# A change to a kernel

A Trainium2 kernel in Tile for eight cores. Each change is traced through the code before it is run; then its result is given, and at the end why.

## The inputs

From the reference program:

~~~python
kernel_name = 'mk_recurrent_d1_jaxref_r2_9564ea'
_drawn_inputs = setup_float32
def setup_float32(seed: int=0):
    np.random.seed(seed)
    _w = jnp.asarray
    def _L0_attn_setup():
        import jax, jax.numpy as jnp
        import numpy as np
        D_MODEL = 1024
        N_HEADS = 16
        HEAD_DIM = D_MODEL // N_HEADS
        SCALE = HEAD_DIM ** (-0.5)
        key = jax.random.key(0)
        ks = jax.random.split(key, 9)
        B, L, D = (4, 2048, D_MODEL)
        s = 1.0 / np.sqrt(D)
        inp = {'x': jax.random.normal(ks[0], (B, L, D), dtype=jnp.float32)}
        inp['Wq'] = jax.random.normal(ks[1], (D, D), dtype=jnp.float32) * s
        inp['bq'] = jnp.zeros((D,), dtype=jnp.float32)
        inp['Wk'] = jax.random.normal(ks[2], (D, D), dtype=jnp.float32) * s
        inp['bk'] = jnp.zeros((D,), dtype=jnp.float32)
        inp['Wv'] = jax.random.normal(ks[3], (D, D), dtype=jnp.float32) * s
        inp['bv'] = jnp.zeros((D,), dtype=jnp.float32)
        inp['Wo'] = jax.random.normal(ks[4], (D, D), dtype=jnp.float32) * s
        inp['bo'] = jnp.zeros((D,), dtype=jnp.float32)
        return inp
    _L0_attn_in = _L0_attn_setup()
    def _L0_ffn_setup():
        import jax, jax.numpy as jnp
        import numpy as np
        E = 8
        K = 2
        CAP = 256
        H = 1024
        F = 4096
        key = jax.random.key(0)
        ks = jax.random.split(key, 6)
        inp = {'hidden_states': jax.random.normal(ks[0], (2, 512, H), jnp.float32), 'router_w': jax.random.normal(ks[1], (E, H), jnp.float32) * (0.01 / np.sqrt(H)), 'w1': jax.random.normal(ks[2], (F, H), jnp.float32) * (1.0 / np.sqrt(H)), 'b1': jax.random.normal(ks[3], (F,), jnp.float32) * 0.01, 'w2': jax.random.normal(ks[4], (H, F), jnp.float32) * (1.0 / np.sqrt(F)), 'b2': jax.random.normal(ks[5], (H,), jnp.float32) * 0.01}
        return inp
    _L0_ffn_in = _L0_ffn_setup()
    _d = {'L0_attn_x': _L0_attn_in['x'], 'L0_attn_Wq': _L0_attn_in['Wq'], 'L0_attn_bq': _L0_attn_in['bq'], 'L0_attn_Wk': _L0_attn_in['Wk'], 'L0_attn_bk': _L0_attn_in['bk'], 'L0_attn_Wv': _L0_attn_in['Wv'], 'L0_attn_bv': _L0_attn_in['bv'], 'L0_attn_Wo': _L0_attn_in['Wo'], 'L0_attn_bo': _L0_attn_in['bo'], 'L0_ffn_router_w': _L0_ffn_in['router_w'], 'L0_ffn_w1': _L0_ffn_in['w1'], 'L0_ffn_b1': _L0_ffn_in['b1'], 'L0_ffn_w2': _L0_ffn_in['w2'], 'L0_ffn_b2': _L0_ffn_in['b2']}
    _x0 = _d['L0_attn_x']
    _d['L0_attn_x'] = jax.random.normal(jax.random.fold_in(jax.random.key(0), 1), (4, 1024, 1024), dtype=_x0.dtype)
    del _x0
    return _d
def setup_float32(seed=0):
    import zlib
    import numpy as np
    out = dict(_drawn_inputs(seed))
    spreads = {'L0_attn_bq': (0.0, 0.432),
     'L0_attn_bk': (0.0, 0.333),
     'L0_attn_bv': (0.0, 0.1),
     'L0_attn_bo': (0.0, 2.0)}
    factors = {'L0_ffn_b1': 8.0, 'L0_ffn_b2': 8.0}
    for name, (base, spread) in spreads.items():
        noise = np.random.default_rng([zlib.crc32(name.encode()), seed]).standard_normal(out[name].shape)
        drawn = base * np.exp(spread * noise) if base else spread * noise
        out[name] = jnp.asarray(drawn.astype(out[name].dtype))
    for name, factor in factors.items():
        out[name] = (out[name] * factor).astype(out[name].dtype)
    return out
def setup_inputs():
    return {k: jnp.asarray(v).astype(jnp.bfloat16) for k, v in setup_float32(0).items()}
~~~

## The kernel

This version passes the check below.

~~~python
import contextlib
import concourse.bass as bass
from concourse import mybir
from concourse.masks import make_identity, make_upper_triangular
ACT = mybir.ActivationFunctionType
ALU = mybir.AluOpType
AX = mybir.AxisListType
BF = mybir.dt.bfloat16
F32 = mybir.dt.float32
U32 = mybir.dt.uint32
I32 = mybir.dt.int32
ALL8 = ("core_a", "core_b", "hbm")
GROUPS = [list(range(8))]
NB = 4
D = 1024
CAP = 256.0
NT = 32
NQ = 4
NG = 2
H = 512
def input_shard_spec():
    return {
        "L0_attn_Wq": (ALL8, None),
        "L0_attn_Wk": (ALL8, None),
        "L0_attn_Wv": (ALL8, None),
        "L0_attn_Wo": ("hbm", None),
        "L0_attn_bq": (ALL8,),
        "L0_attn_bk": (ALL8,),
        "L0_attn_bv": (ALL8,),
        "L0_attn_bo": ("hbm",),
        "L0_ffn_w1": (ALL8, None),
        "L0_ffn_b1": (ALL8,),
        "L0_ffn_w2": (None, ALL8),
        "L0_ffn_b2": ("hbm",),
    }
def kernel(tc, ins, outs):
    nc = tc.nc
    out = outs[0]
    x = ins["L0_attn_x"]
    xrows = x[:, :, :].rearrange("b l d -> (b l) d")
    xhalf = x[:, :, :].rearrange("b l (h d) -> (b l h) d", h=2)
    orows = out[:, :, :].rearrange("b l d -> (b l) d")
    pid_s = nc.sync.partition_id()
    kvd = nc.dram_tensor("kvd", [NB * D, 128], BF)
    TT = nc.vector.tensor_tensor
    TS = nc.vector.tensor_scalar
    STT = nc.vector.scalar_tensor_tensor
    COPY = nc.vector.tensor_copy
    MM = nc.tensor.matmul
    def after(inst, dep):
        tc.add_manual_dep(inst.ins, dep.ins.name, mybir.DependencyInfo(
            mybir.DependencyClass.Sync, mybir.DependencyReason.DATA), reason="pace")
        return inst
    with (
        tc.sbuf_pool(name="const", bufs=1) as cp,
        tc.sbuf_pool(name="big", bufs=1) as bp,
        tc.sbuf_pool(name="work", bufs=2) as wp,
        tc.psum_pool(name="ps", bufs=2) as pp,
        contextlib.ExitStack() as early,
        contextlib.ExitStack() as late,
        tc.manual_schedule(engines={mybir.EngineType.PE, mybir.EngineType.DVE,
                                    mybir.EngineType.Activation, mybir.EngineType.Pool}),
    ):
        ep = early.enter_context(tc.sbuf_pool(name="early", bufs=1))
        pid_v = nc.vector.partition_id()
        rwn = ep.tile([8, D], BF, name="rwn")
        nc.scalar.dma_start(out=rwn[:], in_=ins["L0_ffn_router_w"][:, :])
        wnat = {n: ep.tile([128, D], BF, name="n_" + n) for n in ("Wk", "Wv", "Wq")}
        nc.scalar.dma_start(out=wnat["Wk"][:], in_=ins["L0_attn_Wk"][:, :])
        xs = ep.tile([128, NB, D], BF, name="xs")
        for b in range(NB):
            nc.sync.dma_start(out=xs[:, b, :], in_=x[b, bass.ds(pid_s * 128, 128), :])
        nc.sync.dma_start(out=wnat["Wv"][:], in_=ins["L0_attn_Wv"][:, :])
        bias_b = cp.tile([128, 7], BF, name="bias_b")
        for i, n in enumerate(("bq", "bk", "bv")):
            nc.sync.dma_start(out=bias_b[:, i:i + 1], in_=ins["L0_attn_" + n][:].rearrange("(p o) -> p o", o=1))
        nc.sync.dma_start(
            out=bias_b[:, 3:7], in_=ins["L0_ffn_b1"][:].rearrange("(t p) -> p t", p=128),
            allow_slow_non_contiguous=True)
        w1n = ep.tile([128, 4, D], BF, name="w1n")
        w2n = ep.tile([128, 8, 512], BF, name="w2n")
        won = ep.tile([128, 4, D], BF, name="won")
        bob = cp.tile([128, H], BF, name="bob")
        b2b = cp.tile([128, H], BF, name="b2b")
        ident = cp.tile([128, 128], BF, name="ident")
        make_identity(nc, ident[:])
        ones = cp.tile([128, 128], BF, name="ones")
        nc.vector.memset(ones[:], 1.0)
        triu = ep.tile([128, 128], BF, name="triu")
        make_upper_triangular(nc, triu[:])
        trim = ep.tile([128, 128], BF, name="trim")
        nc.gpsimd.tensor_tensor(out=trim[:], in0=triu[:], in1=ones[:], op=ALU.subtract)
        iota = ep.tile([128, 128], BF, name="iota")
        nc.gpsimd.iota(iota[:], [[1, 128]], base=0, channel_multiplier=0, allow_small_or_imprecise_dtypes=True)
        iota8 = cp.tile([128, 8], F32, name="iota8")
        nc.gpsimd.iota(iota8[:], [[1, 8]], base=0, channel_multiplier=0, allow_small_or_imprecise_dtypes=True)
        iotp = cp.tile([128, 1], F32, name="iotp")
        nc.gpsimd.iota(iotp[:], [[0, 1]], base=0, channel_multiplier=1, allow_small_or_imprecise_dtypes=True)
        iott = ep.tile([128, NT], F32, name="iott")
        nc.gpsimd.iota(iott[:], [[1, NT]], base=0, channel_multiplier=0, allow_small_or_imprecise_dtypes=True)
        iotL = ep.tile([128, 4, 16], BF, name="iotL")
        nc.gpsimd.iota(iotL[:], [[0, 4], [1, 16]], base=1, channel_multiplier=0, allow_small_or_imprecise_dtypes=True)
        iotc = cp.tile([128, 4, 2], F32, name="iotc")
        nc.gpsimd.iota(iotc[:], [[0, 4], [1, 2]], base=0, channel_multiplier=0, allow_small_or_imprecise_dtypes=True)
        mhalf = cp.tile([128, 1], F32, name="mhalf")
        nc.vector.memset(mhalf[:], -0.5)
        onesf = cp.tile([128, H], BF, name="onesf")
        nc.vector.memset(onesf[:], 1.0)
        segm = ep.tile([128, 16, NT], BF, name="segm")
        nc.gpsimd.memset(segm[:], 1.0)
        nc.gpsimd.memset(segm[:, :, 0:1], 0.0)
        def blocks(ap, n=8):
            return [ap[:, k * 128:(k + 1) * 128] for k in range(n)]
        def evac(dst, src, eng):
            if eng == "A":
                return nc.scalar.copy(dst, src)
            if eng == "V":
                return COPY(out=dst, in_=src)
            n = dst.shape[1] // 2
            nc.scalar.copy(dst[:, :n], src[:, :n])
            return COPY(out=dst[:, n:], in_=src[:, n:])
        def transposed(srcs):
            ps = pp.tile([128, 8, 128], BF, name="tps", bufs=2)
            for j, s in enumerate(srcs):
                nc.tensor.transpose(ps[:, j, :], s, ident[:])
            return ps
        def transpose8(dst, srcs, eng):
            return evac(dst, transposed(srcs)[:], eng)
        fillers = []
        def fill(n=1):
            for _ in range(min(n, len(fillers))):
                fillers.pop(0)()
        def ln_part(xt, h, st6=None):
            if st6 is None:
                st6 = wp.tile([128, 2, 6], F32, name="st6")
            nc.vector.bn_stats(out=st6[:, h, :], in_=xt[:, h * 512:(h + 1) * 512])
            return st6
        def ln_stats(xt, stat, rstd, st6=None):
            if st6 is None:
                st6 = ln_part(xt, 0)
            ln_part(xt, 1, st6)
            nc.vector.bn_aggr(out=stat, in_=st6[:])
            TS(out=rstd, in0=stat[:, 1:2], scalar1=1e-5, scalar2=None, op0=ALU.add)
        def ln_rstd(rstd):
            nc.gpsimd.tensor_tensor(out=rstd, in0=rstd, in1=mhalf[:], op=ALU.pow)
        def ln_apply(xt, stat, rstd):
            xn = wp.tile([128, D], BF, name="xn")
            TS(out=xn[:], in0=xt, scalar1=stat[:, 0:1], scalar2=rstd, op0=ALU.subtract, op1=ALU.mult)
            return xn
        def exchange(dst, src, stream, **kw):
            with tc.collective(replica_groups=GROUPS, shared_outs=[dst], shared_ins=[],
                               sems=1, stream=stream) as cc:
                (recv,) = cc.sems
                inc = cc.remote_dma_broadcast_einops(dst, src, remote_sem=recv, **kw)
                return cc.wait_inc(recv, inc, acquire=[dst], acquire_for_writing=[])
        wT = {}
        def make_wT(n, eng):
            wT[n] = cp.tile([128, 8, 128], BF, name="T_" + n)
            return transpose8(wT[n][:], blocks(wnat[n]), eng)
        stat = ep.tile([128, NB, 2], F32, name="stat")
        rstd = ep.tile([128, NB], F32, name="rstd")
        lps = pp.tile([128, NB + 1, 8], F32, name="sm", bufs=1)
        rT = {}
        xnb = {}
        xT = {}
        def raw_T(b, eng):
            rT[b] = ep.tile([128, 8, 128], BF, name="rT", bufs=2)
            transpose8(rT[b][:], blocks(xs[:, b, :]), eng)
        def logits(b):
            for k in range(8):
                MM(lps[:, b, :], lhsT=rT[b][:, k, :], rhs=rwT[:, k, :], start=(k == 0), stop=(k == 7))
        def normalize(b):
            xnb[b] = ln_apply(xs[:, b, :], stat[:, b, :], rstd[:, b:b + 1])
        def xn_T(xn, eng):
            xo = wp.tile([128, 8, 128], BF, name="xo", bufs=3)
            return xo, transpose8(xo[:], blocks(xn), eng)
        def send_x(b, xo):
            xT[b] = bp.tile([128, 8, 8, 128], BF, name=f"xT{b}", tag="xT", bufs=4)
            exchange(xT[b][:], xo[:], "x", repeat="R p k t -> S p R k t")
        def own_stats(b, st6=None):
            ln_stats(xs[:, b, :], stat[:, b, :], rstd[:, b:b + 1], st6)
        own_stats(0)
        ln_rstd(rstd[:, 0:1])
        part = ln_part(xs[:, 1, :], 0)
        rwT = ep.tile([128, 8, 8], BF, name="rwT")
        rps = pp.tile([128, 8, 8], BF, name="tps", bufs=2)
        for k in range(8):
            nc.tensor.transpose(rps[:, k, :], rwn[:, k * 128:(k + 1) * 128], ident[:8, :8])
        nc.scalar.copy(rwT[:], rps[:])
        raw_T(0, "A")
        for k in range(8):
            MM(lps[:, NB, :], lhsT=ones[:], rhs=rwT[:, k, :], start=(k == 0), stop=(k == 7))
        raw_T(1, "A")
        normalize(0)
        own_stats(1, part)
        xo, _ = xn_T(xnb[0], "AV")
        send_x(0, xo)
        logits(0)
        ln_rstd(rstd[:, 1:2])
        own_stats(2)
        raw_T(2, "A")
        logits(1)
        ln_rstd(rstd[:, 2:3])
        own_stats(3)
        raw_T(3, "A")
        logits(2)
        ln_rstd(rstd[:, 3:4])
        normalize(1)
        logits(3)
        lraw = ep.tile([128, NB + 1, 8], F32, name="lraw")
        COPY(out=lraw[:], in_=lps[:])
        lg = ep.tile([128, NB, 8], F32, name="lg")
        top = ep.tile([128, NB, 8], F32, name="top")
        idx = ep.tile([128, NB, 8], U32, name="idx")
        pay = ep.tile([128, NB, 4], F32, name="pay")
        ex4 = ep.tile([128, NB, 8], F32, name="ex4")
        se = ep.tile([128, NB], F32, name="se")
        TT(out=lg[:], in0=lraw[:, NB:NB + 1, :].to_broadcast([128, NB, 8]),
           in1=stat[:, :, 0:1].to_broadcast([128, NB, 8]), op=ALU.mult)
        TT(out=lg[:], in0=lraw[:, 0:NB, :], in1=lg[:], op=ALU.subtract)
        TT(out=lg[:], in0=lg[:], in1=rstd[:].unsqueeze(2).to_broadcast([128, NB, 8]), op=ALU.mult)
        xo, _ = xn_T(xnb[1], "A")
        for b in range(NB):
            nc.vector.max(out=top[:, b, :], in_=lg[:, b, :])
        TT(out=ex4[:], in0=top[:], in1=top[:, :, 0:1].to_broadcast([128, NB, 8]), op=ALU.subtract)
        nc.scalar.activation(ex4[:], ex4[:], ACT.Exp)
        make_wT("Wk", "A")
        make_wT("Wv", "A")
        for b in range(NB):
            nc.vector.max_index(out=idx[:, b, :], in_max=top[:, b, :], in_values=lg[:, b, :])
        COPY(out=pay[:, :, 0:2], in_=idx[:, :, 0:2])
        nc.vector.tensor_reduce(out=se[:], in_=ex4[:], axis=AX.X, op=ALU.add)
        nc.vector.reciprocal(out=se[:], in_=se[:])
        TT(out=pay[:, :, 2:4], in0=ex4[:, :, 0:2], in1=se[:].unsqueeze(2).to_broadcast([128, NB, 2]), op=ALU.mult)
        pall = ep.tile([128, 8, NB, 4], F32, name="pall")
        exchange(pall[:], pay[:], "r", repeat="R p b v -> S p R b v")
        send_x(1, xo)
        bias = cp.tile([128, 7], F32, name="bias")
        COPY(out=bias[:], in_=bias_b[:])
        carry = cp.tile([128, NB], F32, name="carry")
        phk = {}
        kvs = {}
        def proj(w, xt, half):
            ps = pp.tile([128, 512], F32, name="mm", bufs=3)
            for k in range(8):
                MM(ps[:], lhsT=wT[w][:, k, :], rhs=xt[:, half * 4:half * 4 + 4, k, :],
                   start=(k == 0), stop=(k == 7))
            return ps
        def phi(ps, col, tag="ph"):
            ex = wp.tile([128, 512], BF, name="phe")
            nc.scalar.activation(ex[:], ps[:], ACT.Exp, bias=bias[:, col:col + 1])
            re = wp.tile([128, 512], BF, name="phr")
            act = nc.scalar.activation(re[:], ps[:], ACT.Relu, bias=bias[:, col:col + 1])
            ph = wp.tile([128, 512], BF, name=tag)
            STT(out=ph[:], in0=ex[:], scalar=1.0, in1=re[:], op0=ALU.min, op1=ALU.add)
            return ph, act
        psk = {}
        def k_proj(b, half):
            psk[b, half] = proj("Wk", xT[b], half)
        def k_phi(b, half):
            phk[b, half], act = phi(psk[b, half], 1)
            return act
        def k_half(b, half):
            k_proj(b, half)
            return k_phi(b, half)
        def v_half(b, half):
            v_proj(b, half)
            v_sum(b, half)
        psv = {}
        def v_proj(b, half):
            psv[b, half] = proj("Wv", xT[b], half)
        def v_sum(b, half, between=None):
            kv = ep.tile([128, H], F32, name="kv", bufs=2)
            STT(out=kv[:], in0=psv[b, half][:], scalar=bias[:, 2:3], in1=phk[b, half][:], op0=ALU.add, op1=ALU.mult,
                accum_out=carry[:, b:b + 1] if half == 0 else None)
            kvs[b, half] = ep.tile([128, H], BF, name="kvs", bufs=2)
            if between:
                between()
            nc.vector.tensor_tensor_scan(
                out=kvs[b, half][:], data0=onesf[:], data1=kv[:],
                initial=(0.0 if half == 0 else carry[:, b:b + 1]), op0=ALU.mult, op1=ALU.add)
        def kv_store(b, half):
            ps = pp.tile([128, 4, 128], BF, name="kps", bufs=1)
            for j in range(4):
                nc.tensor.transpose(ps[:, j, :], kvs[b, half][:, j * 128:(j + 1) * 128], ident[:])
            kvt = ep.tile([128, 4, 128], BF, name="kvt", bufs=2)
            nc.scalar.copy(kvt[:], ps[:])
            r0 = b * D + half * H
            nc.sync.dma_start(out=kvd[r0:r0 + H, :].rearrange("(j p) c -> p j c", p=128), in_=kvt[:])
        pe = ep.tile([128, 4, NT], F32, name="pe")
        COPY(out=pe[:].rearrange("p v (b r) -> p v b r", r=8), in_=pall[:].rearrange("p r b v -> p v b r"))
        oh = ep.tile([128, 16, NT], BF, name="oh")
        for j in range(2):
            TT(out=oh[:, j * 8:(j + 1) * 8, :], in0=iota8[:].unsqueeze(2).to_broadcast([128, 8, NT]),
               in1=pe[:, j, :].unsqueeze(1).to_broadcast([128, 8, NT]), op=ALU.is_equal)
        run = ep.tile([128, 16, NT], BF, name="run")
        nc.vector.tensor_tensor_scan(
            out=run[:].rearrange("p a t -> p (a t)"), data0=segm[:].rearrange("p a t -> p (a t)"),
            data1=oh[:].rearrange("p a t -> p (a t)"), initial=0.0, op0=ALU.mult, op1=ALU.add)
        ev1 = k_half(0, 0)
        for ft in range(4):
            after(nc.sync.dma_start(out=w1n[:, ft, :], in_=ins["L0_ffn_w1"][ft * 128:(ft + 1) * 128, :]), ev1)
        after(nc.sync.dma_start(out=wnat["Wq"][:], in_=ins["L0_attn_Wq"][:, :]), ev1)
        pos = pp.tile([128, 16, NT], F32, name="sm", bufs=1)
        MM(pos[:], lhsT=trim[:], rhs=oh[:], start=True, stop=False)
        MM(pos[:], lhsT=ones[:], rhs=run[:], start=False, stop=False)
        MM(pos[:, 8:16, :], lhsT=ones[:], rhs=run[:, 0:8, NT - 1:NT].to_broadcast([128, 8, NT]),
           start=False, stop=True)
        kp = ep.tile([128, 16, NT], BF, name="kp")
        STT(out=kp[:], in0=pos[:], scalar=CAP, in1=oh[:], op0=ALU.is_le, op1=ALU.mult)
        kj = ep.tile([128, 2, NT], F32, name="kj")
        nc.vector.tensor_reduce(
            out=kj[:], in_=kp[:].rearrange("p (j e) t -> p j t e", j=2), axis=AX.X, op=ALU.add)
        kept = ep.tile([128, NT], BF, name="kept")
        TT(out=kept[:], in0=kj[:, 0, :], in1=kj[:, 1, :], op=ALU.max)
        krun = ep.tile([128, NT], BF, name="krun")
        nc.vector.tensor_tensor_scan(
            out=krun[:], data0=onesf[:, :NT], data1=kept[:], initial=0.0, op0=ALU.mult, op1=ALU.add)
        v_proj(0, 0)
        pk = pp.tile([128, 2, NT], F32, name="sm", bufs=1)
        MM(pk[:, 0, :], lhsT=trim[:], rhs=kept[:], start=True, stop=False)
        MM(pk[:, 0, :], lhsT=ones[:], rhs=krun[:], start=False, stop=True)
        MM(pk[:, 1, :], lhsT=ones[:], rhs=kept[:], start=True, stop=True)
        si = ep.tile([128, 3, NT], I32, name="si")
        STT(out=si[:, 0, :], in0=pk[:, 0, :], scalar=127.0, in1=kept[:], op0=ALU.add, op1=ALU.mult)
        TS(out=si[:, 1, :], in0=si[:, 0, :], scalar1=127, scalar2=None, op0=ALU.bitwise_and)
        TS(out=si[:, 2, :], in0=si[:, 0, :], scalar1=7, scalar2=None, op0=ALU.arith_shift_right)
        def mine(ap):
            return ap.rearrange("p (b r) -> p b r", r=8)[:, :, bass.ds(pid_v, 1)]
        hif = ep.tile([128, NB, 1], F32, name="hif")
        COPY(out=hif[:], in_=mine(si[:, 1, :]))
        lof = ep.tile([128, NB, 1], F32, name="lof")
        COPY(out=lof[:], in_=mine(si[:, 2, :]))
        til = ep.tile([128, NB, 1], F32, name="til")
        TS(out=til[:], in0=mine(iott[:]), scalar1=1.0, scalar2=None, op0=ALU.add)
        pj = ep.tile([128, 2, NT], F32, name="pj")
        TT(out=pj[:], in0=kj[:], in1=pe[:, 2:4, :], op=ALU.mult)
        ptok = ep.tile([128, NB, 1], F32, name="ptok")
        TT(out=ptok[:], in0=mine(pj[:, 0, :]), in1=mine(pj[:, 1, :]), op=ALU.add)
        rhsB = ep.tile([128, NB, 3, 16], BF, name="rhsB")
        ohl = ep.tile([128, NB, 16], BF, name="ohl")
        TT(out=ohl[:], in0=iotL[:], in1=lof[:].to_broadcast([128, NB, 16]), op=ALU.is_equal)
        TS(out=rhsB[:, :, 0, :], in0=ohl[:], scalar1=iotp[:, 0:1], scalar2=None, op0=ALU.mult)
        TT(out=rhsB[:, :, 1, :], in0=ohl[:], in1=til[:].to_broadcast([128, NB, 16]), op=ALU.mult)
        TT(out=rhsB[:, :, 2, :], in0=ohl[:], in1=ptok[:].to_broadcast([128, NB, 16]), op=ALU.mult)
        ohh = ep.tile([128, NB, 128], BF, name="ohh")
        for b in range(NB):
            TS(out=ohh[:, b, :], in0=iota[:], scalar1=hif[:, b, 0:1], scalar2=None, op0=ALU.is_equal)
        fl = ep.tile([128, 2, NT], F32, name="fl")
        STT(out=fl[:, 0, :], in0=pk[:, 1, :], scalar=0.0, in1=iott[:], op0=ALU.is_gt, op1=ALU.mult)
        TS(out=fl[:, 1, :], in0=pk[:, 1, :], scalar1=128.0, scalar2=64.0, op0=ALU.is_ge, op1=ALU.mult)
        k_proj(0, 1)
        pl = pp.tile([128, 48], F32, name="sm", bufs=1)
        for b in range(NB):
            MM(pl[:], lhsT=ohh[:, b, :], rhs=rhsB[:, b, :, :], start=(b == 0), stop=(b == NB - 1))
        slo = ep.tile([128, 48], BF, name="slo")
        ev = COPY(out=slo[:], in_=pl[:])
        for i in range(4):
            after(nc.sync.dma_start(out=w2n[:, 2 * i:2 * i + 2, :], in_=ins["L0_ffn_w2"][i * 256:(i + 1) * 256, :].rearrange(
                "(t p) f -> p t f", p=128)), ev)
        sla = ep.tile([128, 8, 48], BF, name="sla")
        exchange(sla[:], slo[:], "r", repeat="R p v -> S p R v")
        w1T = cp.tile([128, 4, 8, 128], BF, name="w1T")
        w2T = cp.tile([128, 4, D], BF, name="w2T")
        woT = cp.tile([128, 8, H], BF, name="woT")
        def fill_w1(ft):
            fillers.append(lambda: transpose8(w1T[:, ft, :, :], blocks(w1n[:, ft, :]), "AV"[ft % 2]))
        def fill_wo(et):
            fillers.append(lambda: transpose8(woT[:, :, et * 128:(et + 1) * 128], blocks(won[:, et, :]), "V"))
        def fill_w2(hh):
            def go():
                ps = transposed([w2n[:, 2 * hh + j, ft * 128:(ft + 1) * 128] for ft in range(4) for j in range(2)])
                COPY(out=w2T[:, :, hh * 256:(hh + 1) * 256], in_=ps[:].rearrange("p (f j) h -> p f (j h)", j=2))
            fillers.append(go)
        for ft in range(4):
            fill_w1(ft)
        fillers.append(lambda: make_wT("Wq", "A"))
        for hh in range(4):
            fill_w2(hh)
        for et in range(4):
            fill_wo(et)
        normalize(2)
        xo2, _ = xn_T(xnb[2], "A")
        v_sum(0, 0)
        k_phi(0, 1)
        v_proj(0, 1)
        kv_store(0, 0)
        k_proj(1, 0)
        sl = ep.tile([128, 3, 16], F32, name="sl")
        nc.vector.tensor_reduce(out=sl[:].rearrange("p v s -> p (v s)"),
                                in_=sla[:].rearrange("p r v -> p v r"), axis=AX.X, op=ALU.add)
        tokf = ep.tile([128, 16], F32, name="tokf")
        STT(out=tokf[:], in0=sl[:, 1, :], scalar=128.0, in1=sl[:, 0, :], op0=ALU.mult, op1=ALU.add)
        tokc = ep.tile([128, 16], F32, name="tokc")
        TS(out=tokc[:], in0=tokf[:], scalar1=-128.0, scalar2=0.0, op0=ALU.add, op1=ALU.max)
        own = ep.tile([128, NG, 1], U32, name="own")
        COPY(out=own[:], in_=tokc[:].rearrange("p (g r) -> p g r", g=NG)[:, :, bass.ds(pid_v, 1)])
        xg = [ep.tile([128, D], BF, name=f"xg{g}") for g in range(NG)]
        gat = []
        for g in range(NG):
            gat.append(nc.gpsimd.indirect_dma_start(
                out=xg[g][:], out_offset=None, in_=xrows,
                in_offset=bass.IndirectOffsetOnAxis(ap=own[:, g, :], axis=0)))
        ix2 = ep.tile([128, 16, 2], F32, name="ix2")
        STT(out=ix2[:], in0=tokc[:].unsqueeze(2).to_broadcast([128, 16, 2]), scalar=2.0,
            in1=iotc[:, 0:1, :].to_broadcast([128, 16, 2]), op0=ALU.mult, op1=ALU.add)
        own2 = cp.tile([128, NQ, 1], U32, name="own2")
        COPY(out=own2[:], in_=ix2[:].rearrange("p (q j) c -> p q (j c)", q=NQ)[:, :, bass.ds(pid_v, 1)])
        hp2 = ep.tile([128, 16, 2], F32, name="hp2")
        TS(out=hp2[:], in0=sl[:, 2, :].unsqueeze(2).to_broadcast([128, 16, 2]),
           scalar1=0.5, scalar2=None, op0=ALU.mult)
        hp = cp.tile([128, NQ, 1], F32, name="hp")
        COPY(out=hp[:], in_=hp2[:].rearrange("p (q j) c -> p q (j c)", q=NQ)[:, :, bass.ds(pid_v, 1)])
        tok = cp.tile([128, 16], U32, name="tok")
        COPY(out=tok[:], in_=tokc[:])
        toks = cp.tile([128, 16], U32, name="toks")
        tk2 = ep.tile([128, 16], F32, name="tk2")
        TS(out=tk2[:], in0=sl[:, 1, :], scalar1=0.5, scalar2=32768.0, op0=ALU.is_lt, op1=ALU.mult)
        STT(out=toks[:], in0=tokf[:], scalar=-128.0, in1=tk2[:], op0=ALU.add, op1=ALU.add)
        TT(out=fl[:, 1, :], in0=fl[:, 1, :], in1=iott[:], op=ALU.add)
        flm = ep.tile([128, 2], F32, name="flm")
        nc.vector.tensor_reduce(out=flm[:, 0:1], in_=fl[:, 0, :], axis=AX.X, op=ALU.max)
        nc.vector.tensor_reduce(out=flm[:, 1:2], in_=fl[:, 1, :], axis=AX.X, op=ALU.min)
        fli = cp.tile([128, 2], I32, name="fli")
        ev = COPY(out=fli[:], in_=flm[:])
        after(nc.sync.dma_start(out=won[:], in_=ins["L0_attn_Wo"][:, :].rearrange("(t p) d -> p t d", p=128)), ev)
        after(nc.sync.dma_start(out=bob[:], in_=ins["L0_attn_bo"][:].partition_broadcast(128)), ev)
        after(nc.sync.dma_start(out=b2b[:], in_=ins["L0_ffn_b2"][:].partition_broadcast(128)), ev)
        v_sum(0, 1)
        k_phi(1, 0)
        fill()
        v_proj(1, 0)
        kv_store(0, 1)
        gstat = cp.tile([128, NG, 2], F32, name="gstat")
        grstd = cp.tile([128, NG], F32, name="grstd")
        gT = {}
        xng = {}
        def g_stats(g):
            ln_stats(xg[g][:], gstat[:, g, :], grstd[:, g:g + 1])
            ln_rstd(grstd[:, g:g + 1])
        def g_apply(g):
            xng[g] = ln_apply(xg[g][:], gstat[:, g, :], grstd[:, g:g + 1])
        def send_g(g, xo):
            gT[g] = bp.tile([128, 8, 8, 128], BF, name=f"gT{g}", tag="xT", bufs=4)
            exchange(gT[g][:], xo[:], "x", repeat="R p k t -> S p R k t")
        fill()
        k_proj(1, 1)
        g_stats(0)
        v_sum(1, 0, lambda: g_apply(0))
        xo, ev = xn_T(xng[0], "AV")
        send_g(0, xo)
        send_x(2, xo2)
        k_phi(1, 1)
        v_proj(1, 1)
        kv_store(1, 0)
        fill(2)
        g_stats(1)
        v_sum(1, 1, lambda: g_apply(1))
        normalize(3)
        xo3, ev = xn_T(xnb[3], "A")
        send_x(3, xo3)
        xog1, _ = xn_T(xng[1], "V")
        send_g(1, xog1)
        fill()
        kv_store(1, 1)
        fill(4)
        first = nc.sync.value_load(fli[0:1, 1:2], min_val=0, max_val=127)
        copies = iter(range(NT - 1, -1, -1))
        def copy_tile(dep):
            t = next(copies, None)
            if t is not None:
                after(nc.sync.dma_start(
                    out=orows[t * 128:(t + 1) * 128, :], in_=xrows[t * 128:(t + 1) * 128, :], cond=(first <= t)), dep)
        kvg, pq, ctr, hT, s2 = {}, {}, {}, {}, {}
        def gather_kv(g):
            kvg[g] = lp.tile([128, 8, 128], BF, name="kvg", bufs=2)
            for r in range(8):
                nc.gpsimd.indirect_dma_start(
                    out=kvg[g][:, r, :], out_offset=None, in_=kvd[:, :],
                    in_offset=bass.IndirectOffsetOnAxis(ap=tok[:, g * 8 + r:g * 8 + r + 1], axis=0))
        def gather_x(q):
            nc.gpsimd.indirect_dma_start(
                out=xf[q][:], out_offset=None, in_=xhalf,
                in_offset=bass.IndirectOffsetOnAxis(ap=own2[:, q, :], axis=0))
        def q_proj(g):
            pq[g] = [phi(proj("Wq", gT[g], half), 0, "pq")[0] for half in range(2)]
        def context(g):
            kps = pp.tile([128, 8, 128], BF, name="tps", bufs=2)
            for r in range(8):
                nc.tensor.transpose(kps[:, r, :], kvg[g][:, r, :], ident[:])
            ctx = lp.tile([128, 4, 2, 2, 128], BF, name="ctx")
            for half in range(2):
                STT(out=ctx[:, :, 0, half, :], in0=kps[:, half * 4:half * 4 + 4, :], scalar=0.125,
                    in1=pq[g][half][:].rearrange("p (r t) -> p r t", t=128), op0=ALU.mult, op1=ALU.mult)
            COPY(out=ctx[:, :, 1, :, :], in_=ctx[:, :, 0, :, :])
            ctr[g] = lp.tile([128, 8, 2, 128], BF, name="ctr", bufs=2)
            exchange(ctr[g][:], ctx[:].rearrange("p j c h t -> p (j c) h t"), "c",
                     rearrange="R p S h t -> S p R h t")
        def ffn1(q, then={}):
            if q:
                hT[q] = lp.tile([128, 4, H], BF, name="hT", bufs=1) if q % 2 else hT[0]
            for ft in range(4):
                ps = pp.tile([128, 512], F32, name="mm", bufs=3)
                for k in range(8):
                    MM(ps[:], lhsT=w1T[:, ft, k, :], rhs=gT[q // 2][:, (q % 2) * 4:(q % 2) * 4 + 4, k, :],
                       start=(k == 0), stop=(k == 7))
                act = nc.scalar.activation(hT[q][:, ft, :], ps[:], ACT.Gelu, bias=bias[:, 3 + ft:4 + ft])
                copy_tile(act)
                fill()
                then.get(ft, lambda: None)()
        def ffn2(q, then={}):
            yt = lp.tile([128, 8, H], BF, name="yt", bufs=2)
            for i in range(8):
                j, c = divmod(i, 2)
                ps = pp.tile([128, 512], F32, name="mm", bufs=3)
                for ft in range(4):
                    MM(ps[:], lhsT=hT[q][:, ft, j * 128:(j + 1) * 128], rhs=w2T[:, ft, c * H:c * H + H],
                       start=(ft == 0), stop=(ft == 3))
                ev = nc.scalar.copy(yt[:, i, :], ps[:])
                copy_tile(ev)
                then.get(i, lambda: None)()
            yr[q] = lp.tile([128, 8, H], BF, name="yr", bufs=2)
            exchange(yr[q][:], yt[:], "y", rearrange="R p S e -> S p R e")
        def out_proj(q):
            sps = pp.tile([128, H], F32, name="sps", bufs=1)
            for r in range(8):
                MM(sps[:], lhsT=ctr[q // 2][:, r, q % 2, :], rhs=woT[:, r, :], start=(r == 0), stop=(r == 7))
            s2[q] = lp.tile([128, H], F32, name="s2", bufs=2)
            TT(out=s2[q][:], in0=sps[:], in1=bob[:], op=ALU.add)
            TS(out=s2[q][:], in0=s2[q][:], scalar1=hp[:, q, 0:1], scalar2=None, op0=ALU.mult)
        def finish_sum(q):
            y = yr[q]
            fin[q] = lp.tile([128, H], F32, name="f")
            if q == NQ - 1:
                ps = pp.tile([128, 512], F32, name="mm", bufs=3)
                for r in range(8):
                    MM(ps[:], lhsT=ident[:], rhs=y[:, r, :], start=(r == 0), stop=(r == 7))
                TT(out=fin[q][:], in0=ps[:], in1=b2b[:], op=ALU.add)
                return
            TT(out=y[:, 0:4, :], in0=y[:, 0:4, :], in1=y[:, 4:8, :], op=ALU.add)
            TT(out=y[:, 0:2, :], in0=y[:, 0:2, :], in1=y[:, 2:4, :], op=ALU.add)
            TT(out=fin[q][:], in0=y[:, 0, :], in1=y[:, 1, :], op=ALU.add)
            TT(out=fin[q][:], in0=fin[q][:], in1=b2b[:], op=ALU.add)
        def finish(q):
            f = fin[q]
            th = lp.tile([128, H], F32, name="th")
            nc.scalar.activation(th[:], f[:], ACT.Tanh, scale=hp[:, q, 0:1])
            TT(out=f[:], in0=f[:], in1=s2[q][:], op=ALU.mult)
            STT(out=f[:], in0=th[:], scalar=1.0, in1=f[:], op0=ALU.add, op1=ALU.mult)
            res = lp.tile([128, H], BF, name="res", bufs=1)
            TT(out=res[:], in0=f[:], in1=xf[q][:], op=ALU.add)
            og[q] = lp.tile([128, 8, H], BF, name="og", bufs=2)
            exchange(og[q][:], res[:], "o", repeat="R p e -> S p R e")
        def scatter(q):
            for j in range(4):
                sc = nc.gpsimd.indirect_dma_start(
                    out=orows, out_offset=bass.IndirectOffsetOnAxis(
                        ap=toks[:, q * 4 + j:q * 4 + j + 1], axis=0),
                    in_=og[q][:, 2 * j:2 * j + 2, :].rearrange("p c e -> p (c e)"), in_offset=None,
                    bounds_check=NB * D - 1, oob_is_err=False)
                tc.declare_no_dep(sc.ins, group="scatter", reason="distinct rows")
                tc.add_to_no_dep_group("scatter", sc.ins)
        hT[0] = cp.tile([128, 4, H], BF, name="hT0")
        q_proj(0)
        ffn1(0)
        k_half(2, 0)
        v_half(2, 0)
        fill(99)
        kv_store(2, 0)
        last = nc.values_load(fli[0:1, 0:1], min_val=0, max_val=NT - 1,
                              skip_runtime_bounds_check_because="a tile index from a max over 0..31")
        def kv_half(b, half):
            k_half(b, half)
            v_half(b, half)
            kv_store(b, half)
        with tc.If(last >= 20):
            kv_half(2, 1)
            with tc.If(last >= 24):
                kv_half(3, 0)
                with tc.If(last >= 28):
                    kv_half(3, 1)
        early.close()
        lp = late.enter_context(tc.sbuf_pool(name="late", bufs=1, reuse_waits="tile"))
        xf = [lp.tile([128, H], BF, name=f"xf{q}") for q in range(NQ)]
        yr, fin, og = {}, {}, {}
        gather_kv(0)
        for q in range(NQ):
            gather_x(q)
        ffn2(0)
        context(0)
        q_proj(1)
        gather_kv(1)
        ffn1(1, {1: lambda: out_proj(0), 2: lambda: finish_sum(0)})
        context(1)
        ffn2(1, {2: lambda: finish(0)})
        out_proj(1)
        ffn1(2, {2: lambda: finish_sum(1)})
        out_proj(2)
        ffn2(2, {2: lambda: finish(1)})
        scatter(0)
        scatter(1)
        out_proj(3)
        ffn1(3, {2: lambda: finish_sum(2)})
        ffn2(3, {2: lambda: finish(2)})
        scatter(2)
        finish_sum(3)
        finish(3)
        scatter(3)
~~~

## The check

Each version is built for the chip and then run in the instruction-level simulator with its race detector on. The run must end, and the outputs must be finite and agree with the reference within bounds. A version can fail by a data race, a semaphore race, a deadlock, NaN or inf, wrong values, a read of memory that it has not written, or a refusal by the build. The simulator fills memory that was never written with NaN and refuses most reads of bytes that still belong to an earlier tile. Tile gives a tile its slot at its first write; tiles of one tag take their slots in the order in which the code first writes them, while other ready work may be reordered; a deadlock over slots is found when the kernel is built.

## Change 1, to the kernel above

~~~diff
--- before.py
+++ after.py
@@ -172,7 +172,7 @@
         def normalize(b):
             xnb[b] = ln_apply(xs[:, b, :], stat[:, b, :], rstd[:, b:b + 1])
         def xn_T(xn, eng):
-            xo = wp.tile([128, 8, 128], BF, name="xo", bufs=3)
+            xo = wp.tile([128, 8, 128], BF, name="xo", bufs=4)
             return xo, transpose8(xo[:], blocks(xn), eng)
         def send_x(b, xo):
             xT[b] = bp.tile([128, 8, 8, 128], BF, name=f"xT{b}", tag="xT", bufs=4)
@@ -234,6 +234,15 @@
         TT(out=pay[:, :, 2:4], in0=ex4[:, :, 0:2], in1=se[:].unsqueeze(2).to_broadcast([128, NB, 2]), op=ALU.mult)
         pall = ep.tile([128, 8, NB, 4], F32, name="pall")
         exchange(pall[:], pay[:], "r", repeat="R p b v -> S p R b v")
+        def mine(ap):
+            return ap.rearrange("p (b r) -> p b r", r=8)[:, :, bass.ds(pid_v, 1)]
+        vals = ep.tile([128, NB, 7], BF, name="vals")
+        COPY(out=vals[:, :, 0:1], in_=iotp[:].unsqueeze(1).to_broadcast([128, NB, 1]))
+        TS(out=vals[:, :, 1:2], in0=mine(iott[:]), scalar1=1.0, scalar2=None, op0=ALU.add)
+        COPY(out=vals[:, :, 3:4], in_=stat[:, :, 0:1])
+        COPY(out=vals[:, :, 5:6], in_=rstd[:].unsqueeze(2))
+        TT(out=vals[:, :, 4:5], in0=stat[:, :, 0:1], in1=vals[:, :, 3:4], op=ALU.subtract)
+        TT(out=vals[:, :, 6:7], in0=rstd[:].unsqueeze(2), in1=vals[:, :, 5:6], op=ALU.subtract)
         send_x(1, xo)
         bias = cp.tile([128, 7], F32, name="bias")
         COPY(out=bias[:], in_=bias_b[:])
@@ -325,24 +334,18 @@
         STT(out=si[:, 0, :], in0=pk[:, 0, :], scalar=127.0, in1=kept[:], op0=ALU.add, op1=ALU.mult)
         TS(out=si[:, 1, :], in0=si[:, 0, :], scalar1=127, scalar2=None, op0=ALU.bitwise_and)
         TS(out=si[:, 2, :], in0=si[:, 0, :], scalar1=7, scalar2=None, op0=ALU.arith_shift_right)
-        def mine(ap):
-            return ap.rearrange("p (b r) -> p b r", r=8)[:, :, bass.ds(pid_v, 1)]
         hif = ep.tile([128, NB, 1], F32, name="hif")
         COPY(out=hif[:], in_=mine(si[:, 1, :]))
         lof = ep.tile([128, NB, 1], F32, name="lof")
         COPY(out=lof[:], in_=mine(si[:, 2, :]))
-        til = ep.tile([128, NB, 1], F32, name="til")
-        TS(out=til[:], in0=mine(iott[:]), scalar1=1.0, scalar2=None, op0=ALU.add)
         pj = ep.tile([128, 2, NT], F32, name="pj")
         TT(out=pj[:], in0=kj[:], in1=pe[:, 2:4, :], op=ALU.mult)
-        ptok = ep.tile([128, NB, 1], F32, name="ptok")
-        TT(out=ptok[:], in0=mine(pj[:, 0, :]), in1=mine(pj[:, 1, :]), op=ALU.add)
-        rhsB = ep.tile([128, NB, 3, 16], BF, name="rhsB")
+        TT(out=vals[:, :, 2:3], in0=mine(pj[:, 0, :]), in1=mine(pj[:, 1, :]), op=ALU.add)
         ohl = ep.tile([128, NB, 16], BF, name="ohl")
         TT(out=ohl[:], in0=iotL[:], in1=lof[:].to_broadcast([128, NB, 16]), op=ALU.is_equal)
-        TS(out=rhsB[:, :, 0, :], in0=ohl[:], scalar1=iotp[:, 0:1], scalar2=None, op0=ALU.mult)
-        TT(out=rhsB[:, :, 1, :], in0=ohl[:], in1=til[:].to_broadcast([128, NB, 16]), op=ALU.mult)
-        TT(out=rhsB[:, :, 2, :], in0=ohl[:], in1=ptok[:].to_broadcast([128, NB, 16]), op=ALU.mult)
+        rhsB = ep.tile([128, NB, 7, 16], BF, name="rhsB")
+        TT(out=rhsB[:], in0=ohl[:].unsqueeze(2).to_broadcast([128, NB, 7, 16]),
+           in1=vals[:].unsqueeze(3).to_broadcast([128, NB, 7, 16]), op=ALU.mult)
         ohh = ep.tile([128, NB, 128], BF, name="ohh")
         for b in range(NB):
             TS(out=ohh[:, b, :], in0=iota[:], scalar1=hif[:, b, 0:1], scalar2=None, op0=ALU.is_equal)
@@ -350,15 +353,15 @@
         STT(out=fl[:, 0, :], in0=pk[:, 1, :], scalar=0.0, in1=iott[:], op0=ALU.is_gt, op1=ALU.mult)
         TS(out=fl[:, 1, :], in0=pk[:, 1, :], scalar1=128.0, scalar2=64.0, op0=ALU.is_ge, op1=ALU.mult)
         k_proj(0, 1)
-        pl = pp.tile([128, 48], F32, name="sm", bufs=1)
+        pl = pp.tile([128, 112], F32, name="sm", bufs=1)
         for b in range(NB):
-            MM(pl[:], lhsT=ohh[:, b, :], rhs=rhsB[:, b, :, :], start=(b == 0), stop=(b == NB - 1))
-        slo = ep.tile([128, 48], BF, name="slo")
+            MM(pl[:], lhsT=ohh[:, b, :], rhs=rhsB[:, b, :, :].rearrange("p v s -> p (v s)"), start=(b == 0), stop=(b == NB - 1))
+        slo = ep.tile([128, 112], BF, name="slo")
         ev = COPY(out=slo[:], in_=pl[:])
         for i in range(4):
             after(nc.sync.dma_start(out=w2n[:, 2 * i:2 * i + 2, :], in_=ins["L0_ffn_w2"][i * 256:(i + 1) * 256, :].rearrange(
                 "(t p) f -> p t f", p=128)), ev)
-        sla = ep.tile([128, 8, 48], BF, name="sla")
+        sla = ep.tile([128, 8, 112], BF, name="sla")
         exchange(sla[:], slo[:], "r", repeat="R p v -> S p R v")
         w1T = cp.tile([128, 4, 8, 128], BF, name="w1T")
         w2T = cp.tile([128, 4, D], BF, name="w2T")
@@ -386,9 +389,11 @@
         v_proj(0, 1)
         kv_store(0, 0)
         k_proj(1, 0)
-        sl = ep.tile([128, 3, 16], F32, name="sl")
-        nc.vector.tensor_reduce(out=sl[:].rearrange("p v s -> p (v s)"),
-                                in_=sla[:].rearrange("p r v -> p v r"), axis=AX.X, op=ALU.add)
+        sl = ep.tile([128, 7, 16], F32, name="sl")
+        def merge(a, b):
+            nc.vector.tensor_reduce(out=sl[:, a:b, :].rearrange("p v s -> p (v s)"),
+                                    in_=sla[:, :, a * 16:b * 16].rearrange("p r v -> p v r"), axis=AX.X, op=ALU.add)
+        merge(0, 3)
         tokf = ep.tile([128, 16], F32, name="tokf")
         STT(out=tokf[:], in0=sl[:, 1, :], scalar=128.0, in1=sl[:, 0, :], op0=ALU.mult, op1=ALU.add)
         tokc = ep.tile([128, 16], F32, name="tokc")
@@ -401,6 +406,13 @@
             gat.append(nc.gpsimd.indirect_dma_start(
                 out=xg[g][:], out_offset=None, in_=xrows,
                 in_offset=bass.IndirectOffsetOnAxis(ap=own[:, g, :], axis=0)))
+        merge(3, 7)
+        gst2 = ep.tile([128, 2, 16], F32, name="gst2")
+        slv = sl[:, 3:7, :].rearrange("p (k h) s -> p k h s", h=2)
+        TT(out=gst2[:], in0=slv[:, :, 0, :], in1=slv[:, :, 1, :], op=ALU.add)
+        gst = ep.tile([128, 2, NG, 1], F32, name="gst")
+        for k in range(2):
+            COPY(out=gst[:, k, :, :], in_=gst2[:, k, :].rearrange("p (g r) -> p g r", g=NG)[:, :, bass.ds(pid_v, 1)])
         ix2 = ep.tile([128, 16, 2], F32, name="ix2")
         STT(out=ix2[:], in0=tokc[:].unsqueeze(2).to_broadcast([128, 16, 2]), scalar=2.0,
             in1=iotc[:, 0:1, :].to_broadcast([128, 16, 2]), op0=ALU.mult, op1=ALU.add)
@@ -423,47 +435,42 @@
         nc.vector.tensor_reduce(out=flm[:, 1:2], in_=fl[:, 1, :], axis=AX.X, op=ALU.min)
         fli = cp.tile([128, 2], I32, name="fli")
         ev = COPY(out=fli[:], in_=flm[:])
-        after(nc.sync.dma_start(out=won[:], in_=ins["L0_attn_Wo"][:, :].rearrange("(t p) d -> p t d", p=128)), ev)
-        after(nc.sync.dma_start(out=bob[:], in_=ins["L0_attn_bo"][:].partition_broadcast(128)), ev)
-        after(nc.sync.dma_start(out=b2b[:], in_=ins["L0_ffn_b2"][:].partition_broadcast(128)), ev)
         v_sum(0, 1)
         k_phi(1, 0)
         fill()
         v_proj(1, 0)
         kv_store(0, 1)
-        gstat = cp.tile([128, NG, 2], F32, name="gstat")
-        grstd = cp.tile([128, NG], F32, name="grstd")
         gT = {}
         xng = {}
-        def g_stats(g):
-            ln_stats(xg[g][:], gstat[:, g, :], grstd[:, g:g + 1])
-            ln_rstd(grstd[:, g:g + 1])
         def g_apply(g):
-            xng[g] = ln_apply(xg[g][:], gstat[:, g, :], grstd[:, g:g + 1])
+            xng[g] = ln_apply(xg[g][:], gst[:, 0, g, :], gst[:, 1, g, :])
         def send_g(g, xo):
             gT[g] = bp.tile([128, 8, 8, 128], BF, name=f"gT{g}", tag="xT", bufs=4)
             exchange(gT[g][:], xo[:], "x", repeat="R p k t -> S p R k t")
         fill()
         k_proj(1, 1)
-        g_stats(0)
-        v_sum(1, 0, lambda: g_apply(0))
+        g_apply(0)
         xo, ev = xn_T(xng[0], "AV")
         send_g(0, xo)
-        send_x(2, xo2)
+        after(nc.sync.dma_start(out=won[:], in_=ins["L0_attn_Wo"][:, :].rearrange("(t p) d -> p t d", p=128)), ev)
+        after(nc.sync.dma_start(out=bob[:], in_=ins["L0_attn_bo"][:].partition_broadcast(128)), ev)
+        after(nc.sync.dma_start(out=b2b[:], in_=ins["L0_ffn_b2"][:].partition_broadcast(128)), ev)
+        v_sum(1, 0)
         k_phi(1, 1)
         v_proj(1, 1)
         kv_store(1, 0)
+        fill()
+        g_apply(1)
+        xog1, _ = xn_T(xng[1], "V")
+        normalize(3)
+        xo3, _ = xn_T(xnb[3], "A")
+        v_sum(1, 1)
+        send_x(2, xo2)
+        send_x(3, xo3)
+        send_g(1, xog1)
+        fill(4)
+        kv_store(1, 1)
         fill(2)
-        g_stats(1)
-        v_sum(1, 1, lambda: g_apply(1))
-        normalize(3)
-        xo3, ev = xn_T(xnb[3], "A")
-        send_x(3, xo3)
-        xog1, _ = xn_T(xng[1], "V")
-        send_g(1, xog1)
-        fill()
-        kv_store(1, 1)
-        fill(4)
         first = nc.sync.value_load(fli[0:1, 1:2], min_val=0, max_val=127)
         copies = iter(range(NT - 1, -1, -1))
         def copy_tile(dep):
@@ -525,7 +532,7 @@
             sps = pp.tile([128, H], F32, name="sps", bufs=1)
             for r in range(8):
                 MM(sps[:], lhsT=ctr[q // 2][:, r, q % 2, :], rhs=woT[:, r, :], start=(r == 0), stop=(r == 7))
-            s2[q] = lp.tile([128, H], F32, name="s2", bufs=2)
+            s2[q] = lp.tile([128, H], F32, name="s2", bufs=3)
             TT(out=s2[q][:], in0=sps[:], in1=bob[:], op=ALU.add)
             TS(out=s2[q][:], in0=s2[q][:], scalar1=hp[:, q, 0:1], scalar2=None, op0=ALU.mult)
         def finish_sum(q):
@@ -587,21 +594,23 @@
         for q in range(NQ):
             gather_x(q)
         ffn2(0)
+        gather_kv(1)
+        q_proj(1)
+        ffn1(1)
         context(0)
-        q_proj(1)
-        gather_kv(1)
-        ffn1(1, {1: lambda: out_proj(0), 2: lambda: finish_sum(0)})
+        ffn2(1, {2: lambda: finish_sum(0)})
         context(1)
-        ffn2(1, {2: lambda: finish(0)})
+        out_proj(0)
+        ffn1(2, {0: lambda: finish(0), 2: lambda: finish_sum(1)})
         out_proj(1)
-        ffn1(2, {2: lambda: finish_sum(1)})
         out_proj(2)
-        ffn2(2, {2: lambda: finish(1)})
+        finish(1)
+        ffn2(2)
         scatter(0)
+        out_proj(3)
+        ffn1(3, {2: lambda: finish_sum(2), 3: lambda: finish(2)})
         scatter(1)
-        out_proj(3)
-        ffn1(3, {2: lambda: finish_sum(2)})
-        ffn2(3, {2: lambda: finish(2)})
+        ffn2(3)
         scatter(2)
         finish_sum(3)
         finish(3)
~~~

### Trace

1. Diff in order.
- `xo`: 3 slots to 4.
- `mine` moves up. New `vals` [128,4,7] BF takes position, tile+1, and mean and rstd as high and low parts.
- `til` and `ptok` go. `rhsB` becomes [128,4,7,16], built by one TT.
- `pl`, `slo`, `sla` widen from 48 to 112 columns (`pl` in the "sm" PSUM tag, exchange on stream "r").
- `sl` becomes [128,7,16], reduced in two `merge` calls. `gst2` and `gst` are new.
- `won`, `bob`, `b2b` loads move. `gstat`, `grstd`, `g_stats` go.
- `g_apply`, `xn_T`, `send_x`, `send_g`, `fill` are reordered.
- `s2`: 2 slots to 3.
- The tail is reordered: `gather_kv(1)`, `q_proj(1)`, `ffn1(1)` come before `context(0)`; `out_proj`, `finish`, `scatter` move.

2. `xo` slots. First writes run xo0, xo1, xo2, xog0, xog1, xo3. With 4 slots, xog1 takes xo0's slot and xo3 takes xo1's. Both were sent much earlier. xo2 stays live until `send_x(2, xo2)`, with xog0, xog1 and xo3 in the other three slots. With three slots this order would have jammed; with four it does not.

3. Is every column of `vals` written before the `rhsB` TT? Columns 0, 1, 3, 5, 4, 6 are written after the "r" exchange, column 2 by `TT(out=vals[:, :, 2:3], ...)`. Sources `iotp`, `iott`, `stat`, `rstd` are written earlier; the last `ln_rstd(rstd[:, 3:4])` precedes the `lg` computation. `pid_v` exists from the top. Column 4 reads column 3 after its write, column 6 reads column 5 after its write. All seven are filled.

4. Are the TT operands legal? `ohl` broadcast has free dims 4, 7, 16 with the middle step 0, so three free dims. `vals` broadcast merges to 28 by 16, and the output is contiguous. The Trainium skill, "DVE: scalar operands, raw-bit mode, write accounting and state across instructions", gives tensor-tensor three 3-D patterns, and the partition dim is carried separately. It fits.

5. Values. Positions up to 127 and tile numbers up to 32 are exact in bf16. Column 2 is rounded to bf16 before the multiply by 0 or 1 instead of after, the same result. A mean or rstd is carried as a bf16 high part plus a bf16 rest, about 16 bits. Each slot receives one token over four `b` and eight cores, so the sums only add zeros. `slv` pairs columns (3,4) and (5,6), so k=0 is mean and k=1 is rstd. `own` and `gst` pick the same (g, pid). An empty slot gets mean 0 and rstd 0, so its row is a finite 0.

6. PSUM: `pl` is 112*4 = 448 bytes, inside one bank. `gst[:, 0, g, :]` is [128,1], and `stat[:, 0:1]` of it is legal, as is `gst[:, 1, g, :]`.

7. The "xT" tag, 4 slots: xT0, xT1, gT0, xT2, xT3, gT1, the order as before. xT3 takes xT0's slot (last reader `v_proj(0, 1)`, earlier), gT1 takes xT1's (last reader `v_proj(1, 1)`, earlier). The "mm" tag holds at most psv(1,0) and psk(1,1) across `g_apply(0)`, two of three.

8. Fillers: 1, 1, 1, 4, 2 make 9 pops before `q_proj(0)`: four w1, Wq, four w2. The wo fillers run in `ffn1(0)`. `won` is loaded after `ev`, now the DVE half of the xng[0] evacuation, and its readers come later. Nothing is read unfilled.

9. Space with late open, in bytes per partition.
- const: 3584 + 6144 + 24576 + 4096 + 448 of small tiles = 38848.
- big: 65536.
- work: xn 4096, xo 8192, phe/phr/ph/pq 8192, st6 128 = 20608.
- late: kvg 4096, ctx 4096, ctr 8192, hT 4096, yt, yr, og 49152, s2 6144, f 2048, th 2048, res 1024, xf 4096 = 84992.
- Sum 209984, against 208 KiB = 212992. It fits by 3008, on the approximate usable size that the SBUF page gives.

10. Tail, copies against scatters. `copy_tile` calls: 4, 8, 4, 8, 4, then 4 of the 8 in `ffn2(2)` exhaust 32. `scatter(0)` follows `ffn2(2)`, so no copy is written after a scatter.

11. Tail, late slots. s2[0], s2[1], s2[2] fill three slots; s2[3] needs `finish(0)`, which runs in `ffn1(2)`. "f": `finish(0)` at ft 0 precedes `finish_sum(1)` at ft 2, and `finish(1)` precedes `finish_sum(2)`. og[2] needs `scatter(0)`, written before `ffn1(3)`; og[3] needs `scatter(1)`, also earlier. yr[2] needs `finish_sum(0)`, done in `ffn2(1)`. All of these turn over.

12. Tail, the work pool: does `q_proj(1)` before `context(0)` have slots? `phi(..., 0, "pq")` executes `ph = wp.tile([128, 512], BF, name=tag)` in `wp`, which is `bufs=2`. The tag follows the name here: elsewhere distinct names must give `tag="xT"` to share. `q_proj(0)` makes pq[0][0] and pq[0][1], filling both slots. Their only reader is `in1=pq[g][half][:]...` in `context(0)`.

13. The old tail had `context(0)` and then `q_proj(1)`, so both slots were free. The new tail has `gather_kv(1)`, `q_proj(1)`, `ffn1(1)`, `context(0)`. The first phi of `q_proj(1)` writes a third pq tile by `STT(out=ph[:], in0=ex[:], ...)` on VectorE. That write needs the slot of pq[0][0], released only after the STT of `context(0)`, also on VectorE and later.

14. Could the scheduler run `context(0)` first? `tc.manual_schedule` names PE, DVE, Activation and Pool, so VectorE keeps the written order. The STT of `q_proj(1)` waits for a release behind it on its own queue. Were the tag the variable name "ph" instead, `k_half(2, 0)` would already jam the passing code, so "pq" is its own two-slot tag. No hunk changes its `bufs`.

15. Weighing: the statistics path, the wider exchange, the `xo` count and the space hold. The pq cycle does not depend on data or timing: four pq tiles, two slots, with the releasing reads placed after the third write. It should surface as a slot deadlock while the kernel is built, before any simulation, so no other fault could be met first.

Verdict before the run: it deadlocks (chance of passing: 3 in 100).

### Result

The version deadlocked.

~~~text
concourse.bass_interp.DeadlockException: Deadlock detected!
Tile pq_1240 (needed by I-1241, InstTensorScalarPtr from kernel.py::264) is waiting for a slot of tag 'pq' (without tag= or offset=, a tile's tag is its name) of pool 'work' (bufs=2); all of that tag's slots are held by pq_839, pq_854.
If the tiles on a line above must be live at the same time, raise bufs= for their tag or give some of them another tag.
Core 0, ins I-1256, InstTensorScalarPtr from kernel.py::264 deadlocked waiting for instruction I-1241, InstTensorScalarPtr from kernel.py::264 to start in instruction I-1256
Core 0, ins I-1312, InstTensorScalarPtr from kernel.py::500 deadlocked waiting for instruction I-1256, InstTensorScalarPtr from kernel.py::264 to start in instruction I-1312
Core 0, ins I-1313, InstTensorScalarPtr from kernel.py::500 deadlocked waiting for instruction I-1312, InstTensorScalarPtr from kernel.py::500 to start in instruction I-1313
Core 0, ins I-1314, InstTensorCopy from kernel.py::502 deadlocked waiting for instruction I-1312, InstTensorScalarPtr from kernel.py::500 to complete in instruction I-1314
Core 0, ins I-1314, InstTensorCopy from kernel.py::502 deadlocked waiting for instruction I-1313, InstTensorScalarPtr from kernel.py::500 to complete in instruction I-1314
Core 0, ins I-1319, InstRemoteDMABroadcastHostgenTriggerAnt from kernel.py::154 deadlocked waiting for instruction I-1312, InstTensorScalarPtr from kernel.py::500 to complete in instruction I-1319
Core 0, ins I-1319, InstRemoteDMABroadcastHostgenTriggerAnt from kernel.py::154 deadlocked waiting for instruction I-1314, InstTensorCopy from kernel.py::502 to complete in instruction I-1319
Core 0, ins I-1319, InstRemoteDMABroadcastHostgenTriggerAnt from kernel.py::154 deadlocked waiting for instruction I-1313, InstTensorScalarPtr from kernel.py::500 to complete in instruction I-1319
[cut]
~~~

## Trying a fix

Steps 12 to 14 found this fault: pq_1240 is the third pq tile, pq_839 and pq_854 belong to q_proj(0), I-1241 and I-1256 are q_proj(1)'s phi STTs, and I-1312 and I-1313 are context(0)'s. q_proj(1) needs other slots; the two idle "ph" slots cost no space.

~~~diff
--- before.py
+++ after.py
@@ -491,5 +491,5 @@
                 in_offset=bass.IndirectOffsetOnAxis(ap=own2[:, q, :], axis=0))
         def q_proj(g):
-            pq[g] = [phi(proj("Wq", gT[g], half), 0, "pq")[0] for half in range(2)]
+            pq[g] = [phi(proj("Wq", gT[g], half), 0, "pq" if g == 0 else "ph")[0] for half in range(2)]
         def context(g):
             kps = pp.tile([128, 8, 128], BF, name="tps", bufs=2)
~~~

q_proj(1) now takes the two "ph" slots, whose last readers are v_sum calls earlier on VectorE, inside or before the tc.If arms; no later tile wants them. The phe and phr tags already cross those arms. Space stays at step 9's 209984 bytes. Recounting s2, f, og, yr, hT, ctr and kvg finds no other cycle. The remaining risk is a race or wrong value in the reordered tail or the new statistics, which the build deadlock hid. Chance of passing: 84 in 100.

The patched version passed the check.

The run confirms that taking q_proj(1)'s two tiles from "ph" ends the slot cycle and that no second fault shows; the patched version was not run on a chip. It cures the fault and keeps the whole of change 1, including `q_proj(1)` ahead of `context(0)`. Four slots for "pq" would be another mend, untested: 2048 bytes more, 212032 in all by step 9's count, 960 under its limit.

## Why change 1 failed

The rule is that a tile of a full tag waits for the last use of a tile that holds a slot, while an engine in manual order never takes a later instruction first. It comes from `bufs=2`, the `tc.manual_schedule` line and the message, which gives the tag as the name. Before the change, `context(0)` stood ahead of `q_proj(1)`, so both reads preceded the third write.

On a chip. The build stops while the instructions are being ordered, so no program exists and nothing reaches a chip.

The trace in hindsight. The forecast before the first run was right, and by the right cause. Steps 12 to 14 decided it.

Step 2's "With three slots this order would have jammed" is unproved: the write of xo3 is on ScalarE, and no printed line puts `send_x(2, xo2)` behind it; it was not run. Step 15's "so no other fault could be met first" is too strong: a refusal by the build or a deadlock over another tag could also have stopped the build; the run with the patch shows that neither was there. The space sum in step 9 recounts to 209984, and the copies in step 10 to 32.

The message confirms step 12's reading that the tag follows the name. The patched version keeps every hunk judged in steps 2 to 11, and the new order of the tail with them, and passed. So the statistics path, the wider exchange, the space and the other slots hold together in the simulator, though none of these hunks was tested alone.

To carry over. When a call that makes tiles is moved ahead of the reader of its earlier tiles under `tc.manual_schedule`, count the live tiles per tag against `bufs`, taking the name as tag where none is given. Then check whether the read that frees a slot stands behind the new write on the same engine, or waits for that write through other engines.
